# Attention and output-projection phase reordered so that each batch pair finishes all its heads with its running sums kept in SBUF

A Trainium2 kernel in raw Bass, reviewed for correctness before it was run.

## The reference

~~~python
import numpy as np
import jax
import jax.numpy as jnp
def _softmax(x, axis=-1):
    return jax.nn.softmax(x, axis=axis)
def _gelu(x):
    return jax.nn.gelu(x, approximate=True)
def _silu(x):
    return jax.nn.silu(x)
def _sigmoid(x):
    return jax.nn.sigmoid(x)
def _layernorm(x, axis=-1, eps=1e-05):
    m = jnp.mean(x, axis=axis, keepdims=True)
    v = jnp.var(x, axis=axis, keepdims=True)
    return (x - m) / jnp.sqrt(v + eps)
def _scatter_add(tgt, idx, src, axis=0):
    return tgt.at[idx].add(src)
def _segment_sum(src, seg, n):
    return jax.ops.segment_sum(src, seg, n)
kernel_name = 'mk_prb_d1_jaxref_r4_306c30'
def setup_inputs(seed: int=0):
    np.random.seed(seed)
    _w = jnp.asarray
    def _L0_attn_setup():
        import jax, jax.numpy as jnp
        import numpy as np
        import math
        NH, NKV, D = (32, 8, 128)
        def _alibi_slopes(n):
            cp2 = 2 ** math.floor(math.log2(n))
            base = 2.0 ** (-8.0 / cp2)
            slopes = base ** np.arange(1, cp2 + 1, dtype=np.float32)
            if cp2 != n:
                extra_base = 2.0 ** (-4.0 / cp2)
                extra = extra_base ** np.arange(1, 1 + 2 * (n - cp2), 2, dtype=np.float32)
                slopes = np.concatenate([slopes, extra])
            return slopes.astype(np.float32)
        key = jax.random.key(seed)
        k1, k2, k3 = jax.random.split(key, 3)
        B, S, H = (4, 256, 1024)
        qkv_out = NH * D + 2 * NKV * D
        return {'hidden_states': jax.random.normal(k1, (B, S, H), jnp.float32) * 0.02, 'w_qkv': jax.random.normal(k2, (H, qkv_out), jnp.float32) * 0.02, 'w_o': jax.random.normal(k3, (NH * D, H), jnp.float32) * 0.02}
    _L0_attn_in = _L0_attn_setup()
    def _L0_ffn_setup():
        import jax, jax.numpy as jnp
        import numpy as np
        RANKS = (8, 16, 32, 64)
        TOPK = 1
        SCALING = 1.0 / 4
        key = jax.random.key(seed)
        ks = jax.random.split(key, 7)
        D_IN, D_OUT, MAX_R, N_RANKS = (1024, 1024, 64, len(RANKS))
        B_, S_ = (4, 512)
        return {'hidden_states': jax.random.normal(ks[0], (B_, S_, D_IN), jnp.float32), 'W': jax.random.normal(ks[1], (D_OUT, D_IN), jnp.float32) * 0.02, 'b': jax.random.normal(ks[2], (D_OUT,), jnp.float32) * 0.02, 'A': jax.random.normal(ks[3], (MAX_R, D_IN), jnp.float32) * 0.02, 'B': jnp.zeros((D_OUT, MAX_R), jnp.float32) + jax.random.normal(ks[4], (D_OUT, MAX_R), jnp.float32) * 0.02, 'gate_w': jax.random.normal(ks[5], (N_RANKS, D_IN), jnp.float32) * 0.02, 'gate_b': jax.random.normal(ks[6], (N_RANKS,), jnp.float32) * 0.02}
    _L0_ffn_in = _L0_ffn_setup()
    _d = {'L0_attn_hidden_states': _L0_attn_in['hidden_states'], 'L0_attn_w_qkv': _L0_attn_in['w_qkv'], 'L0_attn_w_o': _L0_attn_in['w_o'], 'L0_ffn_W': _L0_ffn_in['W'], 'L0_ffn_b': _L0_ffn_in['b'], 'L0_ffn_A': _L0_ffn_in['A'], 'L0_ffn_B': _L0_ffn_in['B'], 'L0_ffn_gate_w': _L0_ffn_in['gate_w'], 'L0_ffn_gate_b': _L0_ffn_in['gate_b']}
    _x0 = _d['L0_attn_hidden_states']
    _d['L0_attn_hidden_states'] = jax.random.normal(jax.random.fold_in(jax.random.key(seed), 1), (4, 512, 1024), dtype=_x0.dtype)
    del _x0
    return _d
def reference(L0_attn_hidden_states, L0_attn_w_qkv, L0_attn_w_o, L0_ffn_W, L0_ffn_b, L0_ffn_A, L0_ffn_B, L0_ffn_gate_w, L0_ffn_gate_b):
    def _L0_attn_ref(hidden_states, w_qkv, w_o):
        import jax, jax.numpy as jnp
        import numpy as np
        import math
        NH, NKV, D = (32, 8, 128)
        def _alibi_slopes(n):
            cp2 = 2 ** math.floor(math.log2(n))
            base = 2.0 ** (-8.0 / cp2)
            slopes = base ** np.arange(1, cp2 + 1, dtype=np.float32)
            if cp2 != n:
                extra_base = 2.0 ** (-4.0 / cp2)
                extra = extra_base ** np.arange(1, 1 + 2 * (n - cp2), 2, dtype=np.float32)
                slopes = np.concatenate([slopes, extra])
            return slopes.astype(np.float32)
        B, S, H = hidden_states.shape
        G = NH // NKV
        scale = D ** (-0.5)
        qkv = hidden_states @ w_qkv
        q = qkv[..., :NH * D].reshape(B, S, NKV, G, D)
        k = qkv[..., NH * D:NH * D + NKV * D].reshape(B, S, NKV, D)
        v = qkv[..., NH * D + NKV * D:].reshape(B, S, NKV, D)
        scores = jnp.einsum('bqhgd,bkhd->bhgqk', q, k) * scale
        slopes = jnp.asarray(_alibi_slopes(NH)).reshape(NKV, G)
        pos = jnp.arange(S)
        rel = pos[:, None] - pos[None, :]
        sqrt_dist = jnp.sqrt(jnp.maximum(rel, 0).astype(jnp.float32))
        bias = -slopes[:, :, None, None] * sqrt_dist
        bias = jnp.where(rel[None, None] >= 0, bias, -jnp.inf)
        attn = jax.nn.softmax(scores + bias[None], axis=-1)
        out = jnp.einsum('bhgqk,bkhd->bqhgd', attn, v).reshape(B, S, NH * D)
        return out @ w_o
    def _L0_ffn_ref(hidden_states, W, b, A, B, gate_w, gate_b):
        import jax, jax.numpy as jnp
        import numpy as np
        RANKS = (8, 16, 32, 64)
        TOPK = 1
        SCALING = 1.0 / 4
        bsz, seq, d_in = hidden_states.shape
        out = jnp.einsum('bsd,od->bso', hidden_states, W) + b
        x = hidden_states.reshape(-1, d_in)
        scores = x @ gate_w.T + gate_b
        probs = jax.nn.softmax(scores, axis=-1)
        routing_weights, selected = jax.lax.top_k(probs, TOPK)
        routing_weights = routing_weights / jnp.sum(routing_weights, axis=-1, keepdims=True)
        lora_outputs = jnp.stack([x @ A[:r, :].T @ B[:, :r].T for r in RANKS], axis=1)
        sel = jnp.take_along_axis(lora_outputs, selected[:, :, None], axis=1)
        final = jnp.sum(sel * routing_weights[:, :, None], axis=1)
        return out + final.reshape(bsz, seq, -1)
    x = L0_attn_hidden_states
    xn = _layernorm(x, axis=-1)
    x = x + _L0_attn_ref(xn, L0_attn_w_qkv, L0_attn_w_o) + _L0_ffn_ref(xn, L0_ffn_W, L0_ffn_b, L0_ffn_A, L0_ffn_B, L0_ffn_gate_w, L0_ffn_gate_b)
    return x
_drawn_inputs = setup_inputs
def setup_inputs(seed=0):
    import zlib
    import numpy as np
    out = dict(_drawn_inputs(seed))
    spreads = {}
    factors = {'L0_ffn_b': 3.562, 'L0_ffn_gate_b': 25.518}
    for name, (base, spread) in spreads.items():
        noise = np.random.default_rng([zlib.crc32(name.encode()), seed]).standard_normal(out[name].shape)
        drawn = base * np.exp(spread * noise) if base else spread * noise
        out[name] = jnp.asarray(drawn.astype(out[name].dtype))
    for name, factor in factors.items():
        out[name] = (out[name] * factor).astype(out[name].dtype)
    return out
~~~

## The kernel before

This version passed the check below.

Parts that the change does not touch are left out, as marked.

~~~python
from contextlib import ExitStack
import numpy as np
import concourse.bass as bass
from concourse import mybir
ALU = mybir.AluOpType
ACT = mybir.ActivationFunctionType
AX = mybir.AxisListType
F32 = mybir.dt.float32
F32R = mybir.dt.float32r
P = 128
HIDDEN = 1024
HEADS = 32
KV_HEADS = 8
G = HEADS // KV_HEADS
D = 128
BATCH = 4
SEQ = 512
TOKENS = BATCH * SEQ
SCALE = float(D) ** -0.5
EPS = 1e-5
RANKS = (8, 16, 32, 64)
R = max(RANKS)
E = len(RANKS)
MASKED = 1e36
AG = R + E
LK = R + 1
PAIRS = BATCH // 2
TT = 8
KT = 4
QT = SEQ // P
NP = QT * (QT + 1) // 2 * P
OFF = [P * (i * (i + 1) // 2) for i in range(QT)]
TOFF = {0: 0, 1: 512, 3: 896, 2: 1024}
MATRICES = 7
VALUES, KEYS, FFN, Q0, Q1, Q2, Q3 = range(MATRICES)
QUERIES = {Q0: 0, Q1: 1, Q2: 2, Q3: 3}
STEPS = 7
STARTS = (0, 1, 3)
LAST = Q3
TOTAL = PAIRS * MATRICES * STEPS
UNITS = BATCH * HEADS
SETS = UNITS // G
PARTS = 2 * STEPS
SHARES = (range(0, 4), range(4, 7), range(7, 11), range(11, 14))
OUT_SUMS = ((0, 3), (0, 2), (0, 6), (0, 4), (1, 3), (1, 2), (1, 6), (1, 4))
SUM_SHARES = (range(0, 3), range(3, 4), range(4, 7), range(7, 8))
GROUPS = KV_HEADS
GROUP_UNITS = SETS // GROUPS * G
WO_SUMS = (4, 2, 3, 5)
WO_SUMS_IN = {7: (4,), 8: (2, 3), 9: (5,)}
WO_ORDER = (0, 1, 3, 2, 4, 5, 6)
HIGHS_FIRST = {10: (4, 5)}
HIGHS_LAST = {8: (0, 1), 9: (3, 2), 10: (6,)}
LOWS_EARLY = {10: (2,)}
LOWS_MIDDLE = {9: (0, 1), 10: (4,)}
LOWS_LAST = {9: (3,), 10: (5, 6)}
def block_program(nc, x, w_all, w_o, w_ag, w_lora, gate_b, consts, out):
    with ExitStack() as ctx:
        base = 16512
        def at(name, offset, shape, dt=F32):
            return nc.alloc_sbuf_tensor_at(name, shape, dt, offset=base + offset)
        def sem(name):
            return ctx.enter_context(nc.semaphore(name))
        K = 1024
        x_hi = at("x_hi", 0, [P, STEPS, KT, SEQ], F32R)
        x_lo = at("x_lo", 56 * K, [P, STEPS, KT, SEQ], F32R)
        x_raw = at("x_raw", 56 * K, [P, STEPS, KT, SEQ])
        w_hi = at("w_hi", 112 * K, [P, 3, 1024], F32R)
        w_lo = at("w_lo", 124 * K, [P, 3, 1024], F32R)
        raw = [at(f"raw{i}", (136 + 8 * i) * K, [P, KT * 512]) for i in range(4)]
        res_a = at("res_a", 168 * K, [P, 4, 512])
        res_b = at("res_b", 176 * K, [P, 4, 512])
        res_hi = at("res_hi", 184 * K, [P, 4, 512], F32R)
        lora_hi = at("lora_hi", 184 * K, [P, HIDDEN], F32R)
        lora_lo = at("lora_lo", 188 * K, [P, HIDDEN], F32R)
        lora_raw = at("lora_raw", 176 * K, [P, HIDDEN])
        rows = at("rows", 16 * K, [P, TT, HIDDEN])
        ag_raw = at("ag_raw", 192 * K, [P, 8 * AG])
        ag_hi = at("ag_hi", 192 * K + 2176, [P, 8 * AG], F32R)
# ... lines 80 to 117 left out
        wo_sum = at("wo_sum", 76 * K, [P, STEPS, 2, 1024])
        acc = at("acc", 172 * K, [P, TT, HIDDEN])
        qk_s = nc.dram_tensor("qk_s", (BATCH, HEADS + KV_HEADS, P, 2, SEQ), F32).ap()
        v_s = nc.dram_tensor("v_s", (BATCH, KV_HEADS, P, 2, QT, D), F32).ap()
        acc_s = nc.dram_tensor("acc_s", (TOKENS, HIDDEN), F32).ap()
        lora_s = nc.dram_tensor("lora_s", (2, LK, HIDDEN), F32).ap()
        banks = [ctx.enter_context(nc.psum_tensor(f"ps{i}", [P, 512], F32)) for i in range(8)]
# ... lines 125 to 186 left out
        s_wo_lo = sem("s_wo_lo")
        s_bias = sem("s_bias")
        s_scores = sem("s_scores")
        s_neg_max = sem("s_neg_max")
# ... lines 191 to 202 left out
        s_acc = sem("s_acc")
        s_acc_in = [sem(f"s_acc_in{i}") for i in range(TT)]
        s_out = [sem(f"s_out{i}") for i in range(TT)]
        def number(pr, m, st):
            return (pr * MATRICES + m) * STEPS + st
        def place(n):
            return n // (MATRICES * STEPS), n // STEPS % MATRICES, n % STEPS
        def bank_of(n, s):
            return banks[4 * (n % 2) + s]
        def by_act(n):
            _, m, st = place(n)
            return m != FFN and st in (0, 2, 3)
        def drained(n, s):
            before = sum(by_act(i) == by_act(n) for i in range(n))
            return (s_drain_a if by_act(n) else s_drain_v), 4 * before + s + 1
        def split(n, half):
            return 2 * n + half + 1
        def sums(pr, m):
            return 4 * (pr * MATRICES + m)
        def plain(pr, m):
            return pr * (MATRICES - 1) + m - (m > FFN)
        def stored_h(pr, m, i):
            return 16 * (4 * plain(pr, m) + i)
        def stored(pr, m, i):
            return 16 * (2 * (pr * MATRICES + m) + i)
        def stores_h(pr, m, i):
            return stored_h(pr, m, i) + 16 * 3 * (4 * pr + (min(i, 4) if m == VALUES else 4))
        def stores_r(pr, m, i):
            return stored(pr, m, i) + 16 * 3 * (2 * pr + (min(i, 2) if m == VALUES else 2))
        WEIGHT = (0, 1, 0, 3, 2, 1, 3)
        SUM = {2: 3, 3: 1, 4: 2, 5: 4}
        def loaded(pr, m, st):
            g = pr * MATRICES + m
            return 16 * ((2 * g + 2) if st == 6 else (2 * g + 1) if WEIGHT[st] == 3 else g + 1)
        def turned(pr, t):
            return [bank_of(number(pr, VALUES, 0 if t == 0 else 1), c) for c in range(4)]
        def in_tiles(bank):
            return bank[:, :].rearrange("p (k c) -> p k c", k=KT)
        def unit(n):
            return n // (2 * G) % PAIRS, n // GROUP_UNITS, n // G % 2, n % G
        def fills(n):
            s, c = (n - 2) // G - 1, (n - 2) % G
            if s < 0 or s >= SETS:
                return []
            return [(s, part // STEPS, part % STEPS) for part in SHARES[c]]
        def shaped(n):
            s, c = (n - 1) // G - 1, (n - 1) % G
            if not 0 <= s < SETS:
                return s, [], []
            return s, [OUT_SUMS[i] for i in SUM_SHARES[c]], list(SHARES[c])
        def at_blocks(s, tile):
            one, two = at_raw[s % 2]
            first, second = slice(tile * P, (tile + 1) * P), slice((tile + 2) * P, (tile + 3) * P)
            return one[:, :, first], two[:, :, first], one[:, :, second], two[:, :, second]
        def op_source(s, part):
            tile, k = part // STEPS, part % STEPS
            b11, b21, _, b22 = at_blocks(s, tile)
            return {0: b11, 1: b21, 5: b22}.get(k, op_raw[:, part])
        def making(n, table):
            group, place_ = (n + G) // GROUP_UNITS, (n + G) % GROUP_UNITS
            return [(group, i) for i in table.get(place_, ())] if group < GROUPS else []
        def summed(group, step):
            return len(WO_SUMS) * group + WO_SUMS.index(step) + 1
        def made(group, step):
            return STEPS * group + WO_ORDER.index(step) + 1
        def used(group, step):
            return PARTS * (SETS // GROUPS * group - 1) + STEPS + step + 1
        def wo_source(step):
            return {0: wo_raw[0][:, :], 1: wo_raw[1][:, :], 6: wo_raw[3][:, :], 4: wo_raw[2][:, :],
                    5: wo_raw[1][:, :]}.get(step, wo_sum[:, step, 1])
        block = ctx.enter_context(nc.Block())
        @block.sync
        def _(sp):
# ... lines 276 to 290 left out
            tokens(0, 3)
            for i in range(1, 4):
                weights(0, 0, i, None)
            for pr in range(PAIRS):
                for m in range(MATRICES):
                    if m == VALUES:
                        sp.wait_ge(s_xt, 2 * TT * (pr + 1))
                        sp.dma_start(ag_raw[:, :], w_ag).then_inc(s_ag_raw, 16)
                    follow = None if pr == PAIRS - 1 and m == MATRICES - 1 else (m + 1) % MATRICES
                    if follow is not None:
                        sp.wait_ge(s_sum, sums(pr, m) + 4)
                        sp.wait_ge(s_w_lo, split(number(pr, m, 2), 1))
                        sp.dma_start(raw[0][:, :], w_all[follow, 0]).then_inc(s_raw[0], 16)
                    sp.wait_ge(s_w_lo, split(number(pr, m, 3), 1))
                    sp.dma_start(raw[3][:, :], w_all[m, 3]).then_inc(s_raw[3], 16)
                    if m == LAST and follow is not None:
                        tokens(pr + 1, 0)
                    if follow is not None:
                        sp.wait_ge(s_w_lo, split(number(pr, m, 4), 1))
                        sp.dma_start(raw[2][:, :], w_all[follow, 2]).then_inc(s_raw[2], 16)
                        if m == LAST:
                            tokens(pr + 1, 1)
                        sp.wait_ge(s_w_lo, split(number(pr, m, 5), 1))
                        sp.dma_start(raw[1][:, :], w_all[follow, 1]).then_inc(s_raw[1], 16)
                        if m == LAST:
                            tokens(pr + 1, 2)
                        sp.wait_ge(s_w_lo, split(number(pr, m, 6), 1))
                        sp.dma_start(raw[3][:, :], w_all[follow, 3]).then_inc(s_raw[3], 16)
                        if m == LAST:
                            tokens(pr + 1, 3)
            def out_block(group, i):
                half, pair = i // 2, i % 2
                head = group * G + 2 * pair
                sp.dma_start(wo_raw[i][:, :].rearrange("p (h c) -> p h c", h=2),
                             w_o[bass.ds(head * P, 2 * P), half * 512:(half + 1) * 512].rearrange("(h p) c -> p h c", p=P)
                             ).then_inc(s_wo_raw[i], 16)
            def out_weights(n):
                if n in (1, 2):
                    sp.wait_ge(s_bank, 4 * TOTAL)
                    for i in ((0, 2), (1, 3))[n - 1]:
                        out_block(0, i)
                group = n // GROUP_UNITS
                if n % GROUP_UNITS == 2 * G + 2 and group + 1 < GROUPS:
                    sp.wait_ge(s_wo_lo, STEPS * (group + 1))
                    sp.wait_ge(s_wo_sum, len(WO_SUMS) * (group + 1))
                    for i in range(4):
                        out_block(group + 1, i)
            def sums_home(pr, b, t):
                return bass.ds((pr * TT + b * QT + t) * P, P)
            def take_in(s, tile):
                pr, _, b, _ = unit(s * G)
                for t in (tile, tile + 2):
                    if s >= 2:
                        sp.wait_ge(s_out[b * QT + t], 16 * (s // 2))
                    sp.dma_start(acc[:, b * QT + t, :], acc_s[sums_home(pr, b, t), :]).then_inc(s_acc_in[b * QT + t], 16)
            def put_out(s, tile):
                pr, g, b, _ = unit(s * G)
                sp.wait_ge(s_acc, PARTS * s + STEPS * (tile + 1))
                for t in (tile, tile + 2):
                    to = out if g == GROUPS - 1 else acc_s
                    sp.dma_start(to[sums_home(pr, b, t), :], acc[:, b * QT + t, :]).then_inc(s_out[b * QT + t], 16)
            def sums_in_and_out(n):
                if n == 3:
                    sp.wait_ge(s_store_h, stores_h(2, VALUES, 0))
                    sp.wait_ge(s_store_a, stores_r(2, VALUES, 0))
                    sp.wait_ge(s_store_b, stores_r(2, VALUES, 0))
                if n in range(3, 7):
                    take_in((n - 3) // 2, (n - 3) % 2)
                for s in range(SETS):
                    since = n - G * s - 10
                    if since in (0, 2):
                        put_out(s, since // 2)
                    if since in (1, 3) and s + 2 < SETS:
                        take_in(s + 2, since // 2)
            sp.wait_ge(s_bank, 4 * (number(PAIRS - 1, LAST, 2) + 1))
            for n in range(UNITS):
                pr, g, b, h = unit(n)
                s = n // G
                if n == 0:
                    sp.wait_ge(s_store_h, stores_h(1, VALUES, 0))
                    sp.wait_ge(s_store_a, stores_r(1, VALUES, 0))
                    sp.wait_ge(s_store_b, stores_r(1, VALUES, 0))
                if n >= 2:
                    sp.wait_ge(s_scores, 3 * (n - 1))
                if h == 0:
                    sp.dma_start(k[:, s % 2].bitcast(F32), qk_s[pr * 2 + b, HEADS + g]).then_inc(s_k[s % 2], 16)
                sp.dma_start(q[:, n % 2].bitcast(F32), qk_s[pr * 2 + b, g * G + h]).then_inc(s_q[n % 2], 16)
                if h == 0:
                    if n >= 2 * G:
                        sp.wait_ge(s_o, n - G)
                    sp.dma_start(v[:, s % 2].bitcast(F32),
                                 v_s[pr * 2 + b, g].rearrange("p l t d -> p l (t d)")).then_inc(s_v[s % 2], 16)
                out_weights(n)
                sums_in_and_out(n)
            for n in range(UNITS, UNITS + 3 * G):
                sums_in_and_out(n)
            for tt in range(TT):
                sp.wait_ge(s_out[tt], 16 * SETS // 2)
        @block.gpsimd
        def _(pool):
            pool.dma_start(gbias[:, :], gate_b.partition_broadcast(P)).then_inc(s_const, 16)
            pool.dma_start(slopes[:, :], consts[:, SEQ + P:SEQ + P + HEADS]).then_inc(s_const, 16)
            pool.dma_start(lora_raw[0:LK, :], w_lora).then_inc(s_lora_raw, 16)
            def differences(pr, t):
                i, mine = pr * QT + t, slice(t * P, (t + 1) * P)
                t3, t2, t4 = x_raw[:, 4, :, mine], x_raw[:, 2, :, mine], x_raw[:, 6, :, mine]
                b21, t1, b22 = x_raw[:, 1, :, mine], x_raw[:, 3, :, mine], x_raw[:, 5, :, mine]
                pool.wait_ge(s_t1, i + 1)
                pool.wait_ge(s_x_raw, 3 * i + 2)
                nc.gpsimd.tensor_tensor(t3, b22, t3, ALU.subtract).then_inc(s_t, 1)
                nc.gpsimd.tensor_tensor(t2, b22, t1, ALU.subtract).then_inc(s_t, 1)
                if pr and t == 0:
                    pool.wait_ge(s_bank, 4 * number(pr, VALUES, 0))
                pool.wait_ge(s_x_raw, 3 * i + 3)
                pool.wait_ge(s_t, 3 * i + 2)
                nc.gpsimd.tensor_tensor(t4, b21, t2, ALU.subtract).then_inc(s_t, 1)
            differences(0, 0)
            def store(m, pr, i, j, level, source, signal):
                b = pr * 2 + j
                if m == VALUES:
                    for t in range(QT):
                        pool.dma_start(v_s[b, 4 * i:4 * i + 4, :, level, t, :].rearrange("g p d -> p g d"),
                                       source[:, t, :].rearrange("p (g d) -> p g d", g=4)).then_inc(signal, 16)
                    return
                first = (HEADS if m == KEYS else 8 * QUERIES[m]) + 4 * i
                pool.dma_start(qk_s[b, first:first + 4, :, level, :].rearrange("h p c -> p h c"),
                               source).then_inc(signal, 16)
            def block_of(dram, pr, i, j):
                b = pr * 2 + j
                return dram[bass.ds(b * SEQ, SEQ), i * 512:(i + 1) * 512].rearrange("(t p) c -> p t c", p=P)
            for pr in range(PAIRS):
                for m in range(MATRICES):
                    lo = 3 * plain(pr, m)
# ... lines 424 to 431 left out
                    if m == FFN:
# ... lines 433 to 441 left out
                        pool.wait_ge(s_drain_v, drained(number(pr, m, 1), 3)[1])
                        pool.dma_start(block_of(acc_s, pr, 0, 0), res_a[:, :, :]).then_inc(s_store_a, 16)
                        pool.wait_ge(s_store_a, stores_r(pr, m, 1))
                        pool.dma_start(res_a[:, :, :], block_of(x, pr, 1, 1)).then_inc(s_before_a, 16)
                        pool.wait_ge(s_drain_v, drained(number(pr, m, 4), 3)[1])
                        pool.dma_start(block_of(acc_s, pr, 1, 1), res_a[:, :, :]).then_inc(s_store_a, 16)
                        pool.wait_ge(s_drain_v, drained(number(pr, m, 5), 3)[1])
                        pool.dma_start(block_of(acc_s, pr, 0, 1), res_b[:, :, :]).then_inc(s_store_b, 16)
                        pool.wait_ge(s_store_b, stores_r(pr, m, 1))
                        pool.dma_start(res_b[:, :, :], block_of(x, pr, 1, 0)).then_inc(s_before_b, 16)
                        pool.wait_ge(s_drain_v, drained(number(pr, m, 6), 3)[1])
                        pool.dma_start(block_of(acc_s, pr, 1, 0), res_b[:, :, :]).then_inc(s_store_b, 16)
                        continue
                    for c, (i, j, res, signal) in enumerate(((0, 0, res_a, s_store_a), (1, 1, res_a, s_store_a),
# ... lines 456 to 459 left out
                        store(m, pr, i, j, 1, res[:, :, :], signal)
                    if m == LAST and pr == PAIRS - 1:
                        pool.wait_ge(s_bank, 4 * (number(pr, m, 4) + 1))
                        pool.dma_start(dist[:, :], consts[:, 0:SEQ]).then_inc(s_const, 16)
# ... lines 464 to 466 left out
                    store(m, pr, 1, 0, 1, res_b[:, :, :], s_store_b)
                    if m == LAST and pr + 1 < PAIRS:
                        differences(pr + 1, 0)
            def out_sum(s, tile, k):
# ... lines 471 to 485 left out
            def wo_sums(group, step):
# ... lines 487 to 499 left out
                if step != 4:
                    pool.wait_ge(s_wo_sum, summed(group, 4 if step == 2 else 2))
                if step == 5:
                    pool.wait_ge(s_wo_lo, made(group, 1))
# ... lines 504 to 506 left out
                last.then_inc(s_wo_sum, 1)
            for n in range(UNITS + G + 2):
                s, new_sums, new = shaped(n)
                if new_sums:
# ... lines 511 to 518 left out
        def _(pe):
# ... lines 520 to 545 left out
            LORA = {1: (0, first_batch), 4: (1, second_batch), 5: (0, second_batch), 6: (1, (d_hi, d_lo))}
            def step(pr, m, st):
                n = number(pr, m, st)
                extra = LORA.get(st) if m == FFN else None
                if m == VALUES and st == 1:
                    pe.wait_ge(s_x0_lo, QT * (pr + 1))
# ... lines 552 to 613 left out
            def between(pr, m, st):
# ... lines 615 to 629 left out
                if m == KEYS and st == 2:
# ... lines 631 to 633 left out
                    for half, to in enumerate((one, two)):
                        for i in range(4):
                            tt = 4 * half + i
                            last = pe.transpose(to[:, i * AG:(i + 1) * AG], ag_rows[0:AG, tt * P:(tt + 1) * P],
                                                ident[0:AG, 0:AG])
                        last.then_inc(s_agt, 1)
# ... lines 640 to 649 left out
                if m == LAST and st == 6:
                    if pr + 1 < PAIRS:
                        turn(pr + 1, 0)
                    else:
                        for s in range(3):
                            pe.wait_ge(*drained(n - 1, s))
# ... lines 656 to 663 left out
            def scores(n):
# ... lines 665 to 668 left out
                for c, i in enumerate((3, 2, 0, 1)):
                    if n and i != 1:
                        pe.wait_ge(s_neg_max, QT * (n - 1) + (c + 1 if i else 4))
                    cut, keys = slice(i * P, (i + 1) * P), slice(0, (i + 1) * P)
                    last = product(score_bank[i], (q[:, n % 2, 0, cut], q[:, n % 2, 1, cut]),
# ... lines 674 to 697 left out
            def fill_in(s, tile, k):
                part = tile * STEPS + k
                f = PARTS * s + part
                if s % (SETS // GROUPS) == 0 and tile == 0:
                    pe.wait_ge(s_wo_lo, made(s // (SETS // GROUPS), k))
                pe.wait_ge(s_op_lo, f + 1)
                if f >= 2:
# ... lines 705 to 711 left out
            turn(0, 0)
            for pr in range(PAIRS):
                first_step(pr)
                for m in range(MATRICES):
                    for st in range(1 if m == VALUES else 0, STEPS):
                        after_between(pr, m, st)
                        step(pr, m, st)
            for n in (TOTAL - 2, TOTAL - 1):
                for s in range(4):
                    pe.wait_ge(*drained(n, s))
            for n in range(UNITS + G + 2):
                if 1 <= n < UNITS:
                    scores(n)
                todo = fills(n)
                for f in todo[:1]:
                    fill_in(*f)
                if 1 <= n <= UNITS:
                    transposes(n - 1)
                for f in todo[1:3]:
                    fill_in(*f)
                if 1 <= n <= UNITS:
                    attend(n - 1)
                for f in todo[3:]:
                    fill_in(*f)
        @block.scalar
        def _(act):
            def high(to, source, signal):
                nc.scalar.activation(to, source, ACT.Copy).then_inc(signal, 1)
            def weights(n, half):
# ... lines 741 to 744 left out
                if before >= 0:
                    if before % 2:
                        act.wait_ge(s_bank, 4 * (before // 2 + 1))
                    else:
                        act.wait_ge(s_first, before // 2 + 1)
                if half == 0:
                    if st in SUM:
                        act.wait_ge(s_sum, sums(pr, m) + SUM[st])
                    else:
                        act.wait_ge(s_raw[WEIGHT[st]], loaded(pr, m, st))
                high(w_hi[:, (2 * n + half) % 3, :], raw[WEIGHT[st]][:, half * 1024:(half + 1) * 1024], s_w_hi)
# ... lines 756 to 790 left out
            def leave(n):
# ... lines 792 to 794 left out
                if st in (0, 2, 3):
                    res = res_b if st == 2 else res_a
                    if st == 2:
                        act.wait_ge(s_store_b, stores_r(pr, m, 0))
                    else:
                        act.wait_ge(s_store_a, stores_r(pr, m, 0 if st == 0 else 1))
                    for s in range(4):
                        act.wait_ge(s_bank, 4 * n + s + 1)
# ... lines 803 to 817 left out
                act.wait_ge(*drained(n, 3))
                high(res_hi[:, :, :], (res_b if st == 5 else res_a)[:, :, :], s_res_hi)
            def gate_parts(pr, m, st):
                if m == VALUES and st == 0 and pr == 0:
# ... lines 822 to 835 left out
            def ahead(pr, m, st):
                if m == LAST and pr + 1 < PAIRS:
                    if st == 4:
                        deviation(pr + 1, 0)
# ... lines 840 to 843 left out
                    if st == 6:
                        turned_tile(pr + 1, 0)
                        deviation(pr + 1, 2)
                        normalised(pr + 1, 2)
                if m == LAST and pr + 1 == PAIRS and st == 6:
                    for c in range(QT):
                        exponential(0, c)
# ... lines 851 to 872 left out
            def out_high(s, part):
# ... lines 874 to 876 left out
                if k in (0, 1, 5):
                    act.wait_ge(s_at_raw, G * (s + 1))
                else:
                    act.wait_ge(s_op_sum, len(OUT_SUMS) * s + OUT_SUMS.index((part // STEPS, k)) + 1)
                high(op_hi[:, part], op_source(s, part), s_op_hi)
            def out_split(group, step):
                if group:
                    act.wait_ge(s_fill, used(group, step))
                else:
                    act.wait_ge(s_bank, 4 * TOTAL)
                if step in WO_SUMS:
                    act.wait_ge(s_wo_sum, summed(group, step))
                else:
                    i = {0: 0, 1: 1, 6: 3}[step]
                    act.wait_ge(s_wo_raw[i], 16 * (group + 1))
# ... lines 892 to 900 left out
            normalised(0, 2)
            for pr in range(PAIRS):
                operands(pr)
                for m in range(MATRICES):
# ... lines 905 to 915 left out
                leave(number(pr, MATRICES - 1, STEPS - 1))
            for n in range(UNITS + G + 2):
                s, _, new = shaped(n)
                if 2 <= n < UNITS + 2:
                    outputs(n - 2)
                for part in making(n, HIGHS_FIRST):
                    out_split(*part)
                if 1 <= n < UNITS:
                    exponential(n, 0)
                if 1 <= n <= UNITS:
                    transposed(n - 1)
                if 1 <= n < UNITS:
                    for c in range(1, QT):
                        exponential(n, c)
                for part in new:
                    out_high(s, part)
                if n < UNITS:
                    normalise(n)
                for part in making(n, HIGHS_LAST):
                    out_split(*part)
        @block.vector
        def _(dve):
# ... lines 938 to 1018 left out
            def leave(n):
                pr, m, st = place(n)
                if m == FFN:
                    res = res_b if st in (2, 5, 6) else res_a
                    if st in (0, 3):
                        dve.wait_ge(s_before_a, 16 * (2 * pr + 1 + (st == 3)))
# ... lines 1025 to 1031 left out
                if st in (1, 4, 5):
                    res = res_b if st == 5 else res_a
                    for s in range(4):
                        dve.wait_ge(*drained({1: n - 1, 4: n - 1, 5: n - 3}[st], s))
# ... lines 1036 to 1041 left out
            def results(n):
                pr, m, st = place(n)
                if m == FFN or st not in (1, 4, 5):
                    return
                res = res_b if st == 5 else res_a
                dve.wait_ge(s_res_hi, 3 * plain(pr, m) + {1: 0, 4: 1, 5: 2}[st] + 1)
                low(res[:, :, :], res[:, :, :], res_hi[:, :, :], s_res_lo)
# ... lines 1049 to 1087 left out
            def ahead(pr, m, st):
                if m == LAST and pr + 1 < PAIRS:
                    if st == 4:
                        deviation(pr + 1, 0)
# ... lines 1092 to 1095 left out
                    if st == 6:
                        turned_tile(pr + 1, 0)
                        deviation(pr + 1, 2)
                        reciprocals(pr + 1, 2)
                if m == LAST and pr + 1 == PAIRS and st == 6:
                    dve.wait_ge(s_const, 48)
                    for h in range(G):
                        bias_of(0, h)
                    maxima(0)
            def gate_scores():
# ... lines 1106 to 1112 left out
                p = gate_buf[:, 0]
                e, total, inv, top, rtop, weight, p01, p012 = gate_buf[:, 1], *(gate_col[:, i] for i in range(7))
                dve.wait_ge(s_gate_exp, pr + 1)
                link(nc.vector.tensor_reduce(total, e, AX.X, ALU.add))
                link(nc.vector.reciprocal(inv, total))
                link(nc.vector.tensor_tensor(p, e, inv.unsqueeze(2).to_broadcast([P, TT, E]), ALU.mult))
                nc.vector.tensor_tensor(p01, p[:, :, 0], p[:, :, 1], ALU.max)
                link(nc.vector.tensor_reduce(top, p, AX.X, ALU.max))
                nc.vector.tensor_tensor(p012, p01, p[:, :, 2], ALU.max)
                link(nc.vector.reciprocal(rtop, top))
            def gate_masks():
                top, rtop, weight, p01, p012, *chosen = (gate_col[:, i] for i in range(2, 10))
                link(nc.vector.tensor_tensor(weight, top, rtop, ALU.mult))
                for to, before in zip(chosen, (gate_buf[:, 0, :, 0], p01, p012)):
                    last = nc.vector.tensor_tensor(to, before, top, ALU.is_lt)
                link(last)
                for to in chosen:
                    last = nc.vector.tensor_tensor(to, to, weight, ALU.mult)
                link(last)
                lows = (0,) + RANKS[:-1]
                for low_rank, rank, w in zip(lows, RANKS, [weight] + chosen):
                    last = nc.vector.tensor_tensor(
                        u_mask[:, :, low_rank:rank], ag_out[:, :, low_rank:rank],
                        w.unsqueeze(2).to_broadcast([P, TT, rank - low_rank]), ALU.mult)
                link(last)
                nc.vector.tensor_tensor(d_mask[:, :, :], u_mask[:, 0:QT, :], u_mask[:, QT:TT, :],
                                        ALU.subtract).then_inc(s_u, 1)
            def bias_of(g, h):
                nc.vector.tensor_scalar(bias[:, h, :], dist[:, :], slopes[:, g * G + h:g * G + h + 1], None,
                                        ALU.mult).then_inc(s_bias, 1)
            def maxima(n):
                pr, g, b, h = unit(n)
                dve.wait_ge(s_bias, g * G + h + 1)
                if n >= 2:
                    dve.wait_ge(s_pt, 3 * (n - 1))
                for c, i in enumerate((3, 2, 0, 1)):
                    if i != 1:
                        dve.wait_ge(s_scores, 3 * n + c + 1)
                    nc.vector.tensor_tensor_reduce(
                        out=probs[:, n % 2, OFF[i]:OFF[i] + (i + 1) * P], in0=score_bank[i],
                        in1=bias[:, h, SEQ - (i + 1) * P:SEQ], scale=-SCALE, scalar=3e38,
                        op0=ALU.add, op1=ALU.min, accum_out=neg_max[:, i:i + 1]).then_inc(s_neg_max, 1)
                if b == 1 and pr == PAIRS - 1 and g + 1 < GROUPS:
                    dve.wait_ge(s_neg_max, QT * (n + 1))
                    bias_of(g + 1, h)
            def inverses(n):
                dve.wait_ge(s_exp, QT * (n + 1))
                if n:
                    dve.wait_ge(s_probs, n)
                nc.vector.reciprocal(row_inv[:, :], row_sum[:, :]).then_inc(s_inv, 1)
            def transposed(n):
                for i, (ps, to, width) in enumerate(t_banks):
                    dve.wait_ge(s_pt_hi, 3 * n + i + 1)
                    low(pt_lo[:, to:to + width], ps[:, 0:width], pt_hi[:, to:to + width], s_pt_lo)
            def add_fill(s, tile, k):
                b = s % 2
                f = PARTS * s + tile * STEPS + k
                half, second = {0: (0, 0), 1: (0, 0), 2: (0, 1), 3: (1, 1), 4: (1, 1), 5: (0, 1), 6: (1, 0)}[k]
                tt = b * QT + 2 * second + tile
                dve.wait_ge(s_acc_in[tt], 16 * (s // 2 + 1))
                dve.wait_ge(s_fill, f + 1)
                before = f - {1: 1, 4: 1, 5: 3}.get(k, 7)
                if before >= 0:
                    dve.wait_ge(s_acc, before + 1)
                to = acc[:, tt, half * 512:(half + 1) * 512]
                nc.vector.tensor_tensor(to, fill[f % 2][:, :], to, ALU.add).then_inc(s_acc, 1)
            def out_split(group, step):
                dve.wait_ge(s_wo_hi, made(group, step))
                if step == 2:
                    dve.wait_ge(s_wo_sum, len(WO_SUMS) * (group + 1))
                low(wo[:, step, 1], wo_source(step), wo[:, step, 0], s_wo_lo)
            deviation(0, 0)
            reciprocals(0, 0)
            deviation(0, 1)
            reciprocals(0, 1)
            turned_tile(0, 0)
            weights(0, 0)
            weights(0, 1)
            deviation(0, 2)
            reciprocals(0, 2)
            for pr in range(PAIRS):
                operands(pr)
                for m in range(MATRICES):
                    for st in range(STEPS):
                        n = number(pr, m, st)
                        weights(n + 1, 0)
                        later_operand(pr, m, st, 0)
                        if m or st:
                            leave(n - 1)
                        if st == 1:
                            weight_sums(pr, m, st)
                        if m or st:
# ... lines 1205 to 1212 left out
                leave(number(pr, MATRICES - 1, STEPS - 1))
            for n in range(UNITS + G + 2):
                todo = fills(n)
                if 1 <= n < UNITS:
                    maxima(n)
                for f in todo[:1]:
                    add_fill(*f)
                if 1 <= n <= UNITS:
                    transposed(n - 1)
                for part in making(n, LOWS_EARLY):
                    out_split(*part)
                if n < UNITS:
                    inverses(n)
                for f in todo[1:3]:
# ... lines 1227 to 1242 left out
def kernel(L0_attn_hidden_states, L0_attn_w_qkv, L0_attn_w_o, L0_ffn_W, L0_ffn_b, L0_ffn_A, L0_ffn_B,
# ... lines 1244 to 1262 left out
    args = [nc.dram_tensor(n, a.shape, F32, kind="ExternalInput").ap() for n, a in arrays.items()]
    out = nc.dram_tensor("out", (TOKENS, HIDDEN), F32, kind="ExternalOutput").ap()
# ... lines 1265 to 1268 left out
~~~

## The change

The second half of the kernel used to walk key/value groups outermost and switch between the two batch pairs inside each group, so the running output sums went to DRAM and back for every set. This version walks the pairs outermost: `unit(n)` runs all eight key/value groups of pair 0, then all of pair 1. The sums in `acc` are read once per pair, accumulated over sixteen sets and written once to `out`. In exchange, the `w_o` blocks, their split high and low parts and the ALiBi bias tiles are prepared again for the second pair, so `GROUPS` becomes `PAIRS * KV_HEADS`.

~~~diff
--- before.py
+++ after.py
@@ -43,9 +43,9 @@
 PARTS = 2 * STEPS
 SHARES = (range(0, 4), range(4, 7), range(7, 11), range(11, 14))
 OUT_SUMS = ((0, 3), (0, 2), (0, 6), (0, 4), (1, 3), (1, 2), (1, 6), (1, 4))
 SUM_SHARES = (range(0, 3), range(3, 4), range(4, 7), range(7, 8))
-GROUPS = KV_HEADS
+GROUPS = PAIRS * KV_HEADS
 GROUP_UNITS = SETS // GROUPS * G
 WO_SUMS = (4, 2, 3, 5)
 WO_SUMS_IN = {7: (4,), 8: (2, 3), 9: (5,)}
 WO_ORDER = (0, 1, 3, 2, 4, 5, 6)
@@ -238,9 +238,9 @@
             return [bank_of(number(pr, VALUES, 0 if t == 0 else 1), c) for c in range(4)]
         def in_tiles(bank):
             return bank[:, :].rearrange("p (k c) -> p k c", k=KT)
         def unit(n):
-            return n // (2 * G) % PAIRS, n // GROUP_UNITS, n // G % 2, n % G
+            return n // (UNITS // PAIRS), n // GROUP_UNITS % KV_HEADS, n // G % 2, n % G
         def fills(n):
             s, c = (n - 2) // G - 1, (n - 2) % G
             if s < 0 or s >= SETS:
                 return []
@@ -319,9 +319,9 @@
                         if m == LAST:
                             tokens(pr + 1, 3)
             def out_block(group, i):
                 half, pair = i // 2, i % 2
-                head = group * G + 2 * pair
+                head = group % KV_HEADS * G + 2 * pair
                 sp.dma_start(wo_raw[i][:, :].rearrange("p (h c) -> p h c", h=2),
                              w_o[bass.ds(head * P, 2 * P), half * 512:(half + 1) * 512].rearrange("(h p) c -> p h c", p=P)
                              ).then_inc(s_wo_raw[i], 16)
             def out_weights(n):
@@ -329,9 +329,9 @@
                     sp.wait_ge(s_bank, 4 * TOTAL)
                     for i in ((0, 2), (1, 3))[n - 1]:
                         out_block(0, i)
                 group = n // GROUP_UNITS
-                if n % GROUP_UNITS == 2 * G + 2 and group + 1 < GROUPS:
+                if n % GROUP_UNITS == 7 and group + 1 < GROUPS:
                     sp.wait_ge(s_wo_lo, STEPS * (group + 1))
                     sp.wait_ge(s_wo_sum, len(WO_SUMS) * (group + 1))
                     for i in range(4):
                         out_block(group + 1, i)
@@ -339,29 +339,28 @@
                 return bass.ds((pr * TT + b * QT + t) * P, P)
             def take_in(s, tile):
                 pr, _, b, _ = unit(s * G)
                 for t in (tile, tile + 2):
-                    if s >= 2:
-                        sp.wait_ge(s_out[b * QT + t], 16 * (s // 2))
+                    if pr:
+                        sp.wait_ge(s_out[b * QT + t], 16)
                     sp.dma_start(acc[:, b * QT + t, :], acc_s[sums_home(pr, b, t), :]).then_inc(s_acc_in[b * QT + t], 16)
             def put_out(s, tile):
-                pr, g, b, _ = unit(s * G)
+                pr, _, b, _ = unit(s * G)
                 sp.wait_ge(s_acc, PARTS * s + STEPS * (tile + 1))
                 for t in (tile, tile + 2):
-                    to = out if g == GROUPS - 1 else acc_s
-                    sp.dma_start(to[sums_home(pr, b, t), :], acc[:, b * QT + t, :]).then_inc(s_out[b * QT + t], 16)
+                    sp.dma_start(out[sums_home(pr, b, t), :], acc[:, b * QT + t, :]).then_inc(s_out[b * QT + t], 16)
             def sums_in_and_out(n):
                 if n == 3:
                     sp.wait_ge(s_store_h, stores_h(2, VALUES, 0))
                     sp.wait_ge(s_store_a, stores_r(2, VALUES, 0))
                     sp.wait_ge(s_store_b, stores_r(2, VALUES, 0))
                 if n in range(3, 7):
                     take_in((n - 3) // 2, (n - 3) % 2)
                 for s in range(SETS):
-                    since = n - G * s - 10
-                    if since in (0, 2):
+                    last, since = s % (SETS // PAIRS) >= SETS // PAIRS - 2, n - G * s - 10
+                    if last and since in (0, 2):
                         put_out(s, since // 2)
-                    if since in (1, 3) and s + 2 < SETS:
+                    if last and since in (1, 3) and s + 2 < SETS:
                         take_in(s + 2, since // 2)
             sp.wait_ge(s_bank, 4 * (number(PAIRS - 1, LAST, 2) + 1))
             for n in range(UNITS):
                 pr, g, b, h = unit(n)
@@ -384,9 +383,9 @@
                 sums_in_and_out(n)
             for n in range(UNITS, UNITS + 3 * G):
                 sums_in_and_out(n)
             for tt in range(TT):
-                sp.wait_ge(s_out[tt], 16 * SETS // 2)
+                sp.wait_ge(s_out[tt], 16 * PAIRS)
         @block.gpsimd
         def _(pool):
             pool.dma_start(gbias[:, :], gate_b.partition_broadcast(P)).then_inc(s_const, 16)
             pool.dma_start(slopes[:, :], consts[:, SEQ + P:SEQ + P + HEADS]).then_inc(s_const, 16)
@@ -1141,9 +1140,9 @@
                 nc.vector.tensor_scalar(bias[:, h, :], dist[:, :], slopes[:, g * G + h:g * G + h + 1], None,
                                         ALU.mult).then_inc(s_bias, 1)
             def maxima(n):
                 pr, g, b, h = unit(n)
-                dve.wait_ge(s_bias, g * G + h + 1)
+                dve.wait_ge(s_bias, (pr * KV_HEADS + g) * G + h + 1)
                 if n >= 2:
                     dve.wait_ge(s_pt, 3 * (n - 1))
                 for c, i in enumerate((3, 2, 0, 1)):
                     if i != 1:
@@ -1151,11 +1150,11 @@
                     nc.vector.tensor_tensor_reduce(
                         out=probs[:, n % 2, OFF[i]:OFF[i] + (i + 1) * P], in0=score_bank[i],
                         in1=bias[:, h, SEQ - (i + 1) * P:SEQ], scale=-SCALE, scalar=3e38,
                         op0=ALU.add, op1=ALU.min, accum_out=neg_max[:, i:i + 1]).then_inc(s_neg_max, 1)
-                if b == 1 and pr == PAIRS - 1 and g + 1 < GROUPS:
+                if b == 1 and n + G < UNITS:
                     dve.wait_ge(s_neg_max, QT * (n + 1))
-                    bias_of(g + 1, h)
+                    bias_of((g + 1) % KV_HEADS, h)
             def inverses(n):
                 dve.wait_ge(s_exp, QT * (n + 1))
                 if n:
                     dve.wait_ge(s_probs, n)
@@ -1168,9 +1167,9 @@
                 b = s % 2
                 f = PARTS * s + tile * STEPS + k
                 half, second = {0: (0, 0), 1: (0, 0), 2: (0, 1), 3: (1, 1), 4: (1, 1), 5: (0, 1), 6: (1, 0)}[k]
                 tt = b * QT + 2 * second + tile
-                dve.wait_ge(s_acc_in[tt], 16 * (s // 2 + 1))
+                dve.wait_ge(s_acc_in[tt], 16 * (s // (SETS // PAIRS) + 1))
                 dve.wait_ge(s_fill, f + 1)
                 before = f - {1: 1, 4: 1, 5: 3}.get(k, 7)
                 if before >= 0:
                     dve.wait_ge(s_acc, before + 1)
~~~

## The check

The check is the build for the chip, then a run in the instruction-level simulator with its race detector on. The run must end, and the outputs must be finite and agree with the reference within bounds. The ways it can end:

A. it passes
B. a data race: two accesses to the same memory (SBUF, PSUM or DRAM) that nothing orders, a PSUM bank conflict among them
C. a semaphore race: a wait that different increments can meet, or an increment or clear that is not ordered with a wait and can change what the wait sees
D. deadlock or hang: instructions wait on each other for ever, whether the build finds the cycle, the simulator stops, or the run times out
E. NaN or inf turns up in an output or on the way
F. wrong values: finite, but they differ from the reference by more than the check allows
G. a read of memory that was never written or still holds another tile's data, or an access out of bounds
H. the build refuses the kernel: no space, an operand or instruction that the hardware rules do not allow, or a check of the builder such as low-precision accumulation
I. the chip stops the program with an error

## The review, before the run

**Constants.** `UNITS` = 128, `SETS` = 32 and `PARTS` = 14. `GROUPS` goes from 8 to 16, so `GROUP_UNITS = SETS // GROUPS * G` goes from 16 to 8. Every use of `GROUP_UNITS` has to be traced again.

**Split weights `wo` and `s_wo_hi` / `s_wo_lo` (least trust).** The schedule comes from `making`, which the change leaves alone: `group, place_ = (n + G) // GROUP_UNITS, (n + G) % GROUP_UNITS`, then `table.get(place_, ())`.
- With 16 units per group, `place_` ran 0..15. Keys 7 to 10 meant n = 3, 4, 5, 6 for group 0.
- With 8 units per group, `place_` is only 0..7. At n = 3 it is 7 in group 0. At n = 4 it wraps to place 0 of group 1.
- The tables are unchanged. `HIGHS_FIRST` has key 10, `HIGHS_LAST` has 8, 9, 10, `LOWS_EARLY` has 10, `LOWS_MIDDLE` has 9, 10 and `LOWS_LAST` has 9, 10. None can match.
- Only `WO_SUMS_IN[7] = (4,)` still matches, so GpSimd makes one of the four sums.

ScalarE therefore never calls `out_split`, and `s_wo_hi` stays 0. VectorE never calls its `out_split`, whose `low(wo[:, step, 1], ..., s_wo_lo)` is the visible producer of that semaphore. `s_wo_lo` stays 0.

**Who waits on it.**
- TensorE at n = 6: `fills(6)` gives set 0, parts 0..3. `fill_in(0, 0, 0)` executes `pe.wait_ge(s_wo_lo, made(s // (SETS // GROUPS), k))`, and made(0, 0) = 1. The value is 0 and TensorE stops after `scores(6)`.
- SP at n = 7: the new condition `n % GROUP_UNITS == 7` leads to `sp.wait_ge(s_wo_lo, STEPS * (group + 1))`, which needs 7. The next wait needs `s_wo_sum` at 4, and only 1 arrives.
- VectorE at n = 6: `add_fill` waits `s_fill` ≥ 1, which never comes. ScalarE and GpSimd then run out of work from TensorE.

This is an unsatisfiable semaphore wait, the first cause that the Trainium skill's "Debugging Trainium Hangs" lists. TensorE waits before reading `wo`, so no unwritten read comes first. Up to n = 6 the units match the old order (pair 0, group 0), and the bias overwrites that now come at n = 4 to 6 wait for `s_neg_max`, so likely no new race precedes the stop.

The SP line shows the intended timing: make a group at n % 8 = 3..6, then reload at 7. The shifted modulus in `making` does not express that.

**Checked and sound on their own:**
- `acc` loads: sets 0 and 1 load at n = 3..6. Sets 16 and 17 load after `s_out` ≥ 16, which follows the stores of sets 14 and 15.
- `s_acc_in`: it reaches 16 in pair 0 and 32 in pair 1. `16 * (s // (SETS // PAIRS) + 1)` asks for exactly those.
- `acc` adds across sets: the same region returns at least 22 parts later. `s_acc` ≥ f − 6 covers that.
- `put_out`: set 14 stores at n = 66 and 68, and set 31 at 134 and 136, inside the tail to 139. Each `s_out[tt]` ends at 32 = `16 * PAIRS`.
- Scratch: n = 0 waits for pair 0's stores and n = 3 for all stores. Pair 1 is first read near n = 64.
- Bias: four tiles at the start, then four per group. `(pr * KV_HEADS + g) * G + h + 1` matches, and overwriting waits for `s_neg_max`.
- Indices: `group % KV_HEADS` and `(g + 1) % KV_HEADS` wrap correctly for pair 1.
- `used(group, step)` names tile 1 of the preceding group's last set, which is correct with two sets per group.
- Shapes, dtypes, allocations and numerics are unchanged.

Chances: A 1%, B 1%, C 1%, D 94%, E 0%, F 1%, G 1%, H 1%, I 0%.

Forecast: D.

## The result

The version deadlocked.

~~~text
DeadlockException: Deadlock detected!
simulate(): machine quiescent with 33 timeline(s) still parked — deadlock:
  core 0 I-1166: parked on SemWait { wait: SyncWait { sync_type: semaphore, id: 187, ant_name: Some("s_op_hi"), wait_mode: sem_ge_imm, wait_value: Some(5), wait_reg: None }, receive_overhead_ns: 35 }
  core 0 I-1168: parked on DeviceAcquire { device: Engine { engine: Pool, component: WAIT_STAGE }, role: OTHER, parts: DeviceParts { mask: 65535, mode: 0 } }
  core 0 I-1170: parked on DeviceAcquire { device: Engine { engine: Pool, component: WAIT_STAGE }, role: OTHER, parts: DeviceParts { mask: 65535, mode: 0 } }
  core 0 I-1172: parked on DeviceAcquire { device: Engine { engine: Pool, component: WAIT_STAGE }, role: OTHER, parts: DeviceParts { mask: 65535, mode: 0 } }
  core 0 I-1174: parked on DeviceAcquire { device: Engine { engine: Pool, component: WAIT_STAGE }, role: OTHER, parts: DeviceParts { mask: 65535, mode: 0 } }
  core 0 I-1176: parked on DeviceAcquire { device: Engine { engine: Pool, component: WAIT_STAGE }, role: OTHER, parts: DeviceParts { mask: 65535, mode: 0 } }
  core 0 I-1178: parked on DeviceAcquire { device: Engine { engine: Pool, component: WAIT_STAGE }, role: OTHER, parts: DeviceParts { mask: 65535, mode: 0 } }
  core 0 I-1180: parked on DeviceAcquire { device: Engine { engine: Pool, component: WAIT_STAGE }, role: OTHER, parts: DeviceParts { mask: 65535, mode: 0 } }
  core 0 I-1182: parked on DeviceAcquire { device: Engine { engine: Pool, component: WAIT_STAGE }, role: OTHER, parts: DeviceParts { mask: 65535, mode: 0 } }
  core 0 I-1190: parked on DeviceAcquire { device: Engine { engine: Pool, component: ISSUE_QUEUE }, role: OTHER, parts: DeviceParts { mask: 65535, mode: 0 } }
  core 0 I-19524: parked on SemWait { wait: SyncWait { sync_type: semaphore, id: 181, ant_name: Some("s_pt"), wait_mode: sem_ge_imm, wait_value: Some(16), wait_reg: None }, receive_overhead_ns: 8 }
  core 0 I-19526: parked on DeviceAcquire { device: Engine { engine: Activation, component: WAIT_STAGE }, role: OTHER, parts: DeviceParts { mask: 65535, mode: 0 } }
  core 0 I-19528: parked on DeviceAcquire { device: Engine { engine: Activation, component: WAIT_STAGE }, role: OTHER, parts: DeviceParts { mask: 65535, mode: 0 } }
  core 0 I-19530: parked on DeviceAcquire { device: Engine { engine: Activation, component: WAIT_STAGE }, role: OTHER, parts: DeviceParts { mask: 65535, mode: 0 } }
  core 0 I-19532: parked on DeviceAcquire { device: Engine { engine: Activation, component: WAIT_
~~~

## The repair

A later version passed the same check. Against the failing version:

~~~diff
--- before.py
+++ after.py
@@ -253,20 +253,20 @@
         def at_blocks(s, tile):
             one, two = at_raw[s % 2]
             first, second = slice(tile * P, (tile + 1) * P), slice((tile + 2) * P, (tile + 3) * P)
             return one[:, :, first], two[:, :, first], one[:, :, second], two[:, :, second]
         def op_source(s, part):
             tile, k = part // STEPS, part % STEPS
             b11, b21, _, b22 = at_blocks(s, tile)
             return {0: b11, 1: b21, 5: b22}.get(k, op_raw[:, part])
         def making(n, table):
-            group, place_ = (n + G) // GROUP_UNITS, (n + G) % GROUP_UNITS
-            return [(group, i) for i in table.get(place_, ())] if group < GROUPS else []
+            group, place_ = (n - 3) // GROUP_UNITS, (n - 3) % GROUP_UNITS + 7
+            return [(group, i) for i in table.get(place_, ())] if 0 <= group < GROUPS else []
         def summed(group, step):
             return len(WO_SUMS) * group + WO_SUMS.index(step) + 1
         def made(group, step):
             return STEPS * group + WO_ORDER.index(step) + 1
         def used(group, step):
             return PARTS * (SETS // GROUPS * group - 1) + STEPS + step + 1
         def wo_source(step):
             return {0: wo_raw[0][:, :], 1: wo_raw[1][:, :], 6: wo_raw[3][:, :], 4: wo_raw[2][:, :],
                     5: wo_raw[1][:, :]}.get(step, wo_sum[:, step, 1])
~~~

## Why

**The fault.** The change turns `GROUPS = KV_HEADS` into `GROUPS = PAIRS * KV_HEADS`. `GROUP_UNITS = SETS // GROUPS * G` therefore falls from 32 // 8 * 4 = 16 to 32 // 16 * 4 = 8. The function `making`, which decides in which unit the split weights are made, was left as it was:

`group, place_ = (n + G) // GROUP_UNITS, (n + G) % GROUP_UNITS`

Its tables are keyed 7 to 10. With 16 units per group, n = 3, 4, 5, 6 gave places 7, 8, 9, 10 of group 0. With 8 units, n = 3 still gives place 7, but n = 4 gives place 0 of group 1. Places 8, 9 and 10 no longer exist.

`HIGHS_FIRST`, `HIGHS_LAST`, `LOWS_EARLY`, `LOWS_MIDDLE` and `LOWS_LAST` hold only those keys. ScalarE's `for part in making(n, HIGHS_FIRST)` and `HIGHS_LAST` loops are empty in every trip, and so is VectorE's `LOWS_EARLY` loop. The visible increment of `s_wo_lo`, `low(wo[:, step, 1], wo_source(step), wo[:, step, 0], s_wo_lo)`, is never emitted.

**How the message arises.**
- TensorE, trip n = 6: `scores(6)` comes first, then `fill_in(0, 0, 0)`. That waits `s_wo_lo` ≥ made(0, 0) = 1, and nothing raises it. `transposes(5)` comes later in the same trip.
- ScalarE, trip n = 6: it is parked on `s_pt` with `wait_value: Some(16)`. At three signals per unit, 16 = 3 · 5 + 1 is the first transpose of unit 5. This fits `transposed(5)`, which waits for TensorE's `transposes(5)`.
- GpSimd: it is parked on `s_op_hi` with `wait_value: Some(5)`. Share 0 (parts 0 to 3) is made high at n = 5. Part 4 belongs to n = 6, where ScalarE reaches `out_high` only after `transposed(n - 1)`. GpSimd thus waits for ScalarE.
- VectorE, trip n = 6: by the code it stops in `add_fill` at `dve.wait_ge(s_fill, f + 1)`.

The root is a wait with no increment behind it. The parked engines form a chain that ends there.

**The repair.** The only lines changed are the two in `making`. `(n - 3) // GROUP_UNITS` and `(n - 3) % GROUP_UNITS + 7` give places 7 to 14. Keys 7, 8, 9, 10 of group g fall at n = 8g + 3 to 8g + 6, in one group, with no wrap. The added `0 <= group` drops n < 3, which is now group −1.

The timing fits the consumers. Fills of set 2g begin at n = 8g + 6, and SP's reload `n % GROUP_UNITS == 7` comes one unit after the last key. Each `wo` step is now made, so this is a cure and does not silence the check.

The rest of the change (pair order in `unit`, `take_in`, `put_out`, bias counts, the reload at 7) stands unaltered in the version that passed. It has no fault of its own that this check finds.

**Not settled.** The tool text is cut off before any wait of TensorE, VectorE or SP. Their positions come from the code. The bodies of ScalarE's `transposed` and GpSimd's loop are left out, so those two placements rest on the printed wait values and on the engine named in the lines that follow them.

## On a chip

It would hang on a chip too: TensorE would wait on `s_wo_lo` for a value that no emitted instruction gives, and the run would end in the execution timeout. This rests on the code and on the Trainium skill's "Debugging Trainium Hangs", which names unsatisfiable semaphore waits as a cause of hangs; a chip run is not run.

## The review in hindsight

The review was right in letter and cause. The deciding step was to recompute `GROUP_UNITS` and feed it into a function the diff does not touch: "`place_` is only 0..7. At n = 3 it is 7 in group 0. At n = 4 it wraps to place 0 of group 1." Setting the keys 8, 9 and 10 against that range showed that no `out_split` is emitted, and fills(6) fixed the trip at which TensorE stops. The printed `s_pt` value of 16 fits a TensorE that finished `transposes(4)` and never reached `transposes(5)`.

One sentence is loose: "ScalarE and GpSimd then run out of work from TensorE." The printed GpSimd wait is on `s_op_hi`, which ScalarE raises in `out_high`. GpSimd is one link further down the chain than the review put it. This does not alter the forecast.

## What to carry to other kernels

When a change alters a constant that serves as a modulus or divisor, trace every function that uses it, above all those the diff leaves alone. For a table looked up by a bare remainder, with nothing added to it, compare the largest key with the modulus: a key at or above it never matches, and `table.get(key, ())` then drops the work without any error of its own. For each wait on such a schedule, count the increments that the loops really emit. A wait that the emitted increments cannot meet is a deadlock, and the engines a tool prints first may be several links away from it.
